# A change to a kernel

A Trainium2 kernel in raw Bass. Each change is traced through the code before it is run; then its result is given, and at the end why.

## The inputs

From the reference program:

~~~python
kernel_name = 'mk_xattn_seq_d1_seqx_r4_e9e1e8'
~~~

The reference program's inputs, by name, type and shape:

~~~text
x: float32 [4, 1024, 256]
ctx_1024: float32 [4, 77, 256]
L0_xattn_Wq: float32 [256, 256]
L0_xattn_Wkv: float32 [512, 256]
L0_xattn_Wo: float32 [256, 256]
L0_xattn_bo: float32 [256]
L0_xattn_ln_q_g: float32 [256]
L0_xattn_ln_q_b: float32 [256]
L0_xattn_ln_kv_g: float32 [256]
L0_xattn_ln_kv_b: float32 [256]
L0_xattn_W1: float32 [1024, 256]
L0_xattn_b1: float32 [1024]
L0_xattn_W2: float32 [256, 1024]
L0_xattn_b2: float32 [256]
~~~

## The kernel

This version passes the check below. Parts that the changes do not touch are left out, as marked.

~~~python
from contextlib import ExitStack
import concourse.bass as bass
from concourse import mybir
F32 = mybir.dt.float32
F32R = mybir.dt.float32r
ALU = mybir.AluOpType
ACT = mybir.ActivationFunctionType
AX = mybir.AxisListType
P = 128
B, NQ, NK, D = 4, 1024, 77, 256
H = 16
HD = D // H
DFF = 4 * D
C = 512
QT = C // P
KT = D // P
# ... lines 17 to 19 left out
HPT = P // HD
NP = H // 2
QPT = P // 32
PTR = 4
HALF = P // 2
SCALE = HD ** -0.5
EPS = 1e-5
GQ, BQ, GKV, BKV, B1 = 0, KT, 2 * KT, 3 * KT, 4 * KT
NPAR = 4 * KT + FT
# ... lines 29 to 32 left out
def known(c, *chunks):
    return isinstance(c[0], int) and c in chunks
def beyond_first(c, n, k):
    return upto(step(c, -1), n, k)
def upto(c, n, k=0):
    i, u = c
    return i * (2 * n) + (n * u + k)
def build(nc, x, ctx_in, wqT, wkvT, woT, w1T, w2T, params, bo_d, b2_d, out):
# ... lines 41 to 43 left out
    with es:
# ... lines 45 to 48 left out
        def f32(ap):
            return ap.bitcast(F32)
        wq = [sb(f"wq_{s}", [P, KT, D], F32R) for s in ("hi", "lo")]
# ... lines 52 to 54 left out
        par = sb("par", [P, NPAR])
# ... lines 56 to 58 left out
        ident = sb("ident", [P, P], F32R)
        head_mask = sb("head_mask", [P, HPT])
        pick = sb("pick", [P, NP])
        neg_half = sb("neg_half", [P, QT])
        eps = sb("eps", [P, QT])
        k_split = [sb(f"k_{s}", [P, KT, B * NK], F32R) for s in ("hi", "lo")]
        k_diag = sb("k_diag", [P, KT, HPT, NK], F32R)
        k_rows = sb("k_rows", [P, NP, B * NK])
        k_stack = sb("k_stack", [P, NP, NK], F32R)
        v_all = sb("v_all", [NK, B, D])
# ... lines 69 to 78 left out
        qt = [sb(f"qt_{s}", [P, KT, C], F32R) for s in ("hi", "lo")]
        q_stack = sb("q_stack", [P, NP, C], F32R)
        neg_max = sb("neg_max", [P, QT, H], F32R)
        max_inv = sb("max_inv", [3 * H, C], F32R)
        neg_max_t = max_inv[0:H, :]
        probs = sb("probs", [P, PTR, 2, C])
        o_raw = sb("o_raw", [P, QT, C])
        rsum = sb("rsum", [P, QT, H])
        o_nat = xn
        sums = sb("sums", [HALF, KT, HALF])
        inv = sb("inv", [HALF, KT, HALF])
        inv_rows = f32(max_inv[H:3 * H, :])
        x2 = [sb(f"x2_{u}", [P, QT, D]) for u in range(2)]
# ... lines 92 to 111 stand in the diff
        AB, CD = "AB", "CD"
        CD_BANKS = [BANK["C"], BANK["D"]]
        AB_BANKS = [BANK["A"], BANK["B"]]
        TURNED = [PAIR[0][:, 0, :], PAIR[1][:, 0, :]]
# ... lines 116 to 126 stand in the diff
            ot_ps rsum_ready o_nat_ready at_ps o_hi_ready o_lo_ready op_ps x2_ready
            s_half_ps max_half_ready x2t_ps x2_hi_ready x2_lo_ready x2b_ready h_ps h_full_ready h_hi_ready h_lo_ready
            y_ps y_ready inv_ready o_scaled""".split()
        S = {n: sem(n) for n in names}
        x_loaded = [sem(f"x_loaded_{u}") for u in range(2)]
        max_row_loaded = [sem(f"max_row_loaded_{g}") for g in range(NP)]
        sums_loaded, o_loaded, inv_rows_loaded, inv_loaded = (
            [sem(f"{n}_{t}") for t in range(KT)] for n in ("sums_loaded", "o_loaded", "inv_rows_loaded", "inv_loaded"))
# ... lines 135 to 151 stand in the diff
        def phases(eng, part1, part2):
            def phase(c, p=None):
# ... lines 154 to 164 left out
        def _(sp):
            sp.dma_start(xs[0][:], x_d[0]).then_inc(x_loaded[0], 16)
            sp.dma_start(wq_raw, wqT).then_inc(S["wq_loaded"], 16)
# ... lines 168 to 183 left out
            def spread_inv(c, t):
                sp.wait_ge(inv_rows_loaded[t], beyond_first(c, 32, 32))
                sp.dma_start(inv_all[t], inv_rows[H * t:H * t + H, :].unsqueeze(1).broadcast_to(
                    [H, HPT, C])).then_inc(inv_loaded[t], 16)
            def part1(core, down, nxt, prev):
# ... lines 189 to 196 left out
                if isinstance(i, int) and i * 2 + u == NC - 1:
                    for s in range(2):
                        q = slice(2 * s, 2 * s + 2)
                        sp.wait_ge(S["y_ready"], upto(down, 2, s + 1))
                        sp.dma_start(out_d[i * 2 + u][:, q, :], x2[u][:, q, :]).then_inc(out_stored[u], 16)
                else:
# ... lines 203 to 209 stand in the diff
                    gather_o(tail, 2)
                    rows_of_inv(tail, 0)
                    gather_o(tail, 3)
                    spread_inv(tail, 0)
                    rows_of_inv(tail, 1)
                    if front is None:
                        spread_inv(tail, 1)
# ... lines 217 to 249 stand in the diff
            sp.wait_ge(S["x2_ready"], upto(FIRST, 2, 2))
            sp.dma_start(xs[0][:], x_d[2]).then_inc(x_loaded[0], 16)
# ... lines 252 to 254 left out
            part2(SECOND, THIRD, FIRST, True)
            phases(sp, part1, part2)
            sp.wait_ge(out_stored[0], 16 * (NC // 2))
            sp.wait_ge(out_stored[1], 16 * (NC // 2) + 16)
# ... lines 259 to 265 stand in the diff
            pool.memset(v_ones[:], 1.0).then_inc(S["v_set"], 1)
# ... lines 267 to 279 stand in the diff
                                   pattern=[[0, NP]], channel_multiplier=1).then_inc(S[after], 1)
            pool.memset(f32(q_stack[:]), 0.0).then_inc(S["q_zeroed"], 1)
            pool.wait_ge(S["half_set"], 2)
            pool.wait_ge(S["ctx_mv"], B)
            pool.tensor_scalar(var_eps[0:NK, :], ctx_mv[:, :, 1], EPS, None, ALU.add).then_inc(S["ctx_var"], 1)
# ... lines 285 to 297 left out
            def lo(dst, raw, hi, ready, done):
                pool.wait_ge(S[ready], 1)
                pool.tensor_tensor(dst, raw, hi, ALU.subtract).then_inc(S[done], 1)
            def spread_keys(b, ts=(0, 1)):
                for t in ts:
                    kd = f32(k_split[0][:, t, bass.ds(b * NK, NK)])
                    pool.tensor_tensor(k_diag[:, t, :, :], kd.unsqueeze(1).broadcast_to([P, HPT, NK]),
                                       head_mask[:].unsqueeze(2).broadcast_to([P, HPT, NK]), ALU.mult
                                       ).then_inc(S["k_diag_ready"], 1)
            def choose_keys(b):
                pool.tensor_copy(k_stack[:], k_rows[:, :, bass.ds(b * NK, NK)]).then_inc(S["k_stack_ready"], 1)
            pool.wait_ge(S["ctx_rstd"], 1)
            norm(FIRST)
            pool.wait_ge(S["mask_ready"], 1)
# ... lines 312 to 315 left out
            pool.wait_ge(S["rstd_ready"], upto(SECOND, 1, 1))
            pool.wait_ge(S["xt_ps"], upto(FIRST, KT, KT))
# ... lines 318 to 330 stand in the diff
            lo(w2[1][:], w2_raw, f32(w2[0][:]), "w2_hi_ready", "w2_lo_ready")
            lo(w1[1][:], w1_raw, f32(w1[0][:]), "w1_hi_ready", "w1_lo_ready")
            def part1(core, down, nxt, prev):
# ... lines 334 to 336 left out
                if nxt is not None and nxt[1] == 0:
                    pool.wait_ge(S["s_ps"], upto(core, QT * KT, QT * KT))
                    spread_keys(nxt[0])
                    pool.wait_ge(S["st_ps"], upto(core, NP, NP))
                    choose_keys(nxt[0])
            def part2(tail, front, up, new_batch):
                if up is not None:
                    _, u = up
                    pool.wait_ge(S["x2t_ps"], upto(up, KT, KT))
                    pool.tensor_tensor(x2[u][:], x2[u][:], b2_row[:].unsqueeze(1).broadcast_to([P, QT, D]),
# ... lines 347 to 364 stand in the diff
            act.dma_start(b2_row[:], b2_d).then_inc(S["rows_loaded"], 16)
            def place_values(b):
                act.activation(v_ones[:, :, :, 0],
                               v_all[:, bass.ds(b, 1), :].rearrange("k o (h d) -> k (o h) d", d=HD), ACT.Copy
                               ).then_inc(S["v_ones_ready"], 1)
            def turned_hi(c, banks):
                for k in range(KT):
                    act.wait_ge(S["xt_ps"], upto(c, KT, k + 1))
                    act.activation(xt[0][:, k, :], banks[k], ACT.Copy).then_inc(S["xt_hi_ready"], 1)
            def queries_hi(c, banks):
                for t in range(KT):
                    act.wait_ge(S["q_ps"], upto(c, KT, t + 1))
                    act.activation(qt[0][:, t, :], banks[t], ACT.Identity, bias=q_bias[:, t:t + 1]
                                   ).then_inc(S["q_hi_ready"], 1)
            def turned_x2(c, banks):
# ... lines 380 to 393 stand in the diff
                               scale=par[:, GKV + k:GKV + k + 1], bias=par[:, BKV + k:BKV + k + 1]
                               ).then_inc(S["ctx_t_ready"], 1)
            turned_hi(FIRST, TURNED)
            for t in range(KT):
                act.wait_ge(S["kd_ps"], t + 1)
                act.activation(k_split[0][:, t, :], BANK[CD[t]][:, 0:B * NK], ACT.Copy
# ... lines 400 to 414 stand in the diff
                    act.wait_ge(S["pv_ps"], upto(core, QT, (g - PTR) // 2 + 1))
# ... lines 416 to 432 stand in the diff
                act.activation(o_raw[:, j, :], BANK[AB[j % 2]], ACT.Copy).then_inc(S["o_raw_ready"], 1)
            for w, raw, name in ((w2, w2_raw, "w2"), (w1, w1_raw, "w1")):
                act.wait_ge(S[name + "_loaded"], 16)
                act.activation(w[0][:], raw, ACT.Copy).then_inc(S[name + "_hi_ready"], 1)
            for k in range(KT):
                act.wait_ge(S["at_ps"], k + 1)
                act.activation(xt[0][:, k, :], BANK[AB[k]], ACT.Copy).then_inc(S["o_hi_ready"], 1)
# ... lines 440 to 474 left out
            def part2(tail, front, up, new_batch):
                if up is None:
                    return
                if front is not None:
                    turned_hi(front, TURNED)
                silu_of(up, 0, 1)
                if front is not None:
                    queries_hi(front, PROJ)
                if front is not None and new_batch:
                    act.wait_ge(S["pv_ps"], upto(tail, QT, QT))
                    place_values(front[0])
                silu_of(up, 2, 3, 4, 5)
                if tail is not None:
                    scaled_hi(tail, 0)
                silu_of(up, 6, 7)
                if tail is not None:
                    scaled_hi(tail, 1)
# ... lines 492 to 497 stand in the diff
            for b in range(B):
                dve.wait_ge(S["ctx_stats"], b + 1)
                dve.bn_aggr(ctx_mv[:, b, :], stats[0:NK, b, :]).then_inc(S["ctx_mv"], 1)
# ... lines 501 to 509 left out
            def normalise(c):
                _, u = c
                dve.wait_ge(S["rstd_ready"], upto(c, 1, 1))
                for q in range(QT):
                    dve.tensor_scalar(xn[:, q, :], xs[u][:, q, :], mv[:, q, 0:1], rstd[:, q:q + 1],
                                      ALU.subtract, ALU.mult).then_inc(S["xn_ready"], 1)
# ... lines 516 to 519 left out
            def queries_lo(c, banks, t):
                dve.wait_ge(S["q_hi_ready"], upto(c, KT, t + 1))
# ... lines 522 to 536 stand in the diff
            dve.wait_ge(S["ctx_rstd"], 1)
            for b in range(B):
                dve.tensor_scalar(ctx[:, b, :], ctx[:, b, :], ctx_mv[:, b, 0:1], ctx_rstd[:, b:b + 1],
                                  ALU.subtract, ALU.mult).then_inc(S["ctx_normed"], 1)
            normalise(FIRST)
            dve.wait_ge(S["qb_ps"], 1)
# ... lines 543 to 549 stand in the diff
                turned_lo(FIRST, TURNED, k)
            stats_of(SECOND)
            mean_var(SECOND)
            for t in range(KT):
# ... lines 554 to 565 stand in the diff
                t = slice(2 * g, 2 * g + 2)
                dve.wait_ge(S["h_full_ready"], upto(c, FT, 2 * g + 2))
                dve.tensor_copy(h[0][:, t, :], h_full[:, t, :]).then_inc(S["h_hi_ready"], 1)
                dve.wait_ge(S["h_hi_ready"], upto(c, FT // 2, g + 1))
                dve.tensor_tensor(h[1][:, t, :], h_full[:, t, :], f32(h[0][:, t, :]), ALU.subtract
                                  ).then_inc(S["h_lo_ready"], 1)
            def save_o(c, *js):
                if c is not None:
                    for j in js:
                        dve.wait_ge(S["pv_ps"], upto(c, QT, j + 1))
                        dve.tensor_copy(o_raw[:, j, :], BANK[AB[j % 2]]).then_inc(S["o_raw_ready"], 1)
            def invert_sums(c, t):
                dve.wait_ge(sums_loaded[t], beyond_first(c, 32, 32))
                dve.reciprocal(inv[:, t, :], sums[:, t, :]).then_inc(S["inv_ready"], 1)
            def scale_o(c, t):
                dve.wait_ge(o_loaded[t], beyond_first(c, 32, 32))
                dve.wait_ge(inv_loaded[t], beyond_first(c, 16, 16))
                dve.tensor_tensor(o_raw[:, 2 * t, :], o_all[t], inv_all[t], ALU.mult
                                  ).then_inc(S["o_scaled"], 1)
# ... lines 585 to 594 left out
            def o_lo(c, k):
                dve.wait_ge(S["o_hi_ready"], upto(c, KT, k + 1))
                dve.tensor_tensor(xt[1][:, k, :], AB_BANKS[k] if known(c, FIRST) else o_raw[:, 2 * k, :],
                                  f32(xt[0][:, k, :]), ALU.subtract).then_inc(S["o_lo_ready"], 1)
# ... lines 599 to 645 left out
                divide_o(q)
# ... lines 647 to 653 stand in the diff
            x2_lo(FIRST, CD_BANKS)
            save_o(SECOND, 1)
# ... lines 656 to 668 stand in the diff
                    if not late:
                        split_h(down, 2)
                    split_h(down, 3)
                    add_y(down, 0)
                    if late:
                        add_o(prev, AB_BANKS)
# ... lines 675 to 684 left out
                if nxt is not None:
                    mean_var(nxt)
                    normalise(nxt)
                save_o(core, 1)
                add_y(down, 0)
# ... lines 690 to 696 stand in the diff
                            turned_lo(front, TURNED, k)
                if up is not None:
                    split_h(up, 0)
                if tail is not None:
                    invert_sums(tail, 1)
                if front is not None:
                    for t in range(KT):
                        queries_lo(front, PROJ, t)
                    find_max(front, 0)
                    find_max(front, 1)
                if tail is not None:
                    scale_o(tail, 0)
                if front is not None:
                    find_max(front, 2)
                if tail is not None:
# ... lines 712 to 718 stand in the diff
                if tail is not None:
                    scale_o(tail, 1)
# ... lines 721 to 727 stand in the diff
            def turn(dst, src, n=P):
                return pe.transpose(dst, src, f32(ident[0:n, 0:n]))
            def keep_busy(bank, n):
                for _ in range(n):
                    turn(bank[:, 0:P], f32(ident[:]))
            pe.wait_ge(S["ident_ready"], 1)
            keep_busy(BANK["D"], 42)
            for k in range(KT):
                for b in range(B):
                    pe.wait_ge(S["ctx_normed"], b + 1)
                    last = turn(BANK[AB[k]][:, b * NK:(b + 1) * NK], ctx[:, b, k * P:(k + 1) * P], NK)
                last.then_inc(S["ctx_ps"], 1)
            def turn_x(c, banks, k):
                pe.wait_ge(S["xn_ready"], upto(c, QT, QT))
                for q in range(QT):
                    last = turn(banks[k][:, q * P:(q + 1) * P], xn[:, q, k * P:(k + 1) * P])
                last.then_inc(S["xt_ps"], 1)
            def project_q(c, banks, ts=(0, 1)):
                pe.wait_ge(S["xt_lo_ready"], upto(c, KT, KT))
                for t in ts:
                    for n, (w, a) in enumerate(SPLITS):
                        for k in range(KT):
                            last = pe.matmul(banks[t], wq[w][:, k, t * P:(t + 1) * P], xt[a][:, k, :],
# ... lines 751 to 755 left out
            def scores(c, q, new_batch, ts=(0, 1)):
                for t in ts:
                    if q > 0:
                        pe.wait_ge(S["max_ready"], upto(c, QT * KT, KT * (q - 1) + t + 1))
                    else:
                        if known(c, FIRST):
                            pe.wait_ge(S["q_hi_ready"], t + 1)
                        else:
                            pe.wait_ge(S["q_lo_ready"], upto(c, KT, t + 1))
                        if new_batch:
                            pe.wait_ge(S["k_diag_ready"], c[0] * KT + t + 1)
                    for a in range(2):
                        last = half_scores(PAIR[t][:, a, :], q, t, a)
                    last.then_inc(S["s_ps"], 1)
            def scores_by_bank(c, q, t):
                n = KT * q + t
                if n == 0:
                    pe.wait_ge(S["q_lo_ready"], upto(c, KT, KT))
                else:
                    pe.wait_ge(S["max_half_ready"], n)
                half_scores(CD_BANKS[0], q, t, 0).then_inc(S["s_half_ps"], 1)
# ... lines 777 to 814 stand in the diff
                if g == 0:
                    pe.wait_ge(S["q_stack_loaded"], upto(core, Q_DMAS * 16, Q_DMAS * 16))
                    if core[1] == 0:
                        pe.wait_ge(S["k_stack_ready"], core[0] + 1)
                if g >= 2:
                    pe.wait_ge(S["exp_ready"], upto(core, NP, g - 1))
# ... lines 821 to 839 stand in the diff
                        last = pe.matmul(PAIR[g][0:NK, e, :], ident[0:H, r:r + 1].broadcast_to([H, NK]), neg_max_t,
                                         start=False, stop=True, skip_group_check=True)
                    last.then_inc(S["st_ps"], 1)
            def up_tile(c, f):
# ... lines 844 to 851 left out
                for n, (w, a) in enumerate(SPLITS):
                    for k in range(KT):
                        last = pe.matmul(BANK[CD[f % 2]], w1[w][:, k, f * P:(f + 1) * P], x2t[a][:, k, :],
                                         start=(n == 0 and k == 0), stop=(n == 2 and k == KT - 1))
                last.then_inc(S["h_ps"], 1)
            def values(core, j):
# ... lines 858 to 864 left out
                for n in range(4):
                    last = pe.matmul(BANK[AB[j % 2]][32 * n:32 * n + 32, :],
# ... lines 867 to 870 left out
            def project_o(c, banks, halves=(0, 1)):
                pe.wait_ge(S["o_lo_ready"], upto(c, KT, KT))
                for s in halves:
                    for q in range(2):
                        m = 0
                        for a, w in SPLITS:
                            for k in range(KT):
                                last = pe.matmul(banks[s][:, q * D:(q + 1) * D],
# ... lines 879 to 881 left out
                    last.then_inc(S["op_ps"], 1)
            def turn_x2(c, banks):
                pe.wait_ge(S["x2_ready"], upto(c, 2, 2))
                _, u = c
                for k in range(KT):
                    for q in range(QT):
                        last = turn(banks[k][:, q * P:(q + 1) * P], x2[u][:, q, k * P:(k + 1) * P])
                    last.then_inc(S["x2t_ps"], 1)
            def turn_o(q):
                for j in range(QT):
# ... lines 892 to 914 stand in the diff
            pair_scores(FIRST, 4)
# ... lines 916 to 925 stand in the diff
            values(FIRST, 3)
            pe.wait_ge(S["o_raw_ready"], upto(FIRST, QT, QT))
            pe.wait_ge(S["exp_ready"], upto(FIRST, NP, NP))
# ... lines 929 to 936 left out
            for k in range(KT):
                for q in range(QT):
                    last = turn(AB_BANKS[k][:, q * P:(q + 1) * P], o_nat[:, q, k * P:(k + 1) * P])
# ... lines 940 to 946 stand in the diff
            pe.wait_ge(S["wo_lo_ready"], 1)
            project_o(FIRST, CD_BANKS, (0,))
            pair_scores(SECOND, 2)
            pair_scores(SECOND, 3)
            project_o(FIRST, CD_BANKS, (1,))
# ... lines 952 to 963 left out
            pe.wait_ge(S["exp_ready"], upto(SECOND, NP, NP))
            turn_x(THIRD, TURNED, 0)
            turn_x(THIRD, TURNED, 1)
            up_tile(FIRST, 3)
            project_q(THIRD, PROJ)
# ... lines 969 to 975 stand in the diff
                    for s in halves:
# ... lines 977 to 980 left out
                        for q in range(2):
                            for n, (a, w) in enumerate(SPLITS):
                                last = pe.matmul(BANK[CD[s]][:, q * D:(q + 1) * D],
# ... lines 984 to 986 left out
                        if f == FT - 1:
                            last.then_inc(S["y_ps"], 1)
# ... lines 989 to 1012 left out
            def part2(tail, front, up, new_batch):
                def up_tiles(*fs):
                    for f in fs:
                        if up is not None:
                            up_tile(up, f)
                if tail is None:
                    up_tiles(*range(FT))
                    return
                if front is None:
                    values(tail, 3)
                    up_tiles(*range(FT))
                    return
                pe.wait_ge(S["exp_ready"], upto(tail, NP, NP - 1))
                turn_x(front, TURNED, 0)
                values(tail, 3)
                pe.wait_ge(S["exp_ready"], upto(tail, NP, NP))
                turn_x(front, TURNED, 1)
                up_tiles(0, 1)
                project_q(front, PROJ)
                up_tiles(2, 3)
                scores(front, 0, new_batch)
                up_tiles(4)
                scores(front, 1, new_batch)
                up_tiles(5)
                scores(front, 2, new_batch)
# ... lines 1038 to 1044 stand in the diff
    import concourse.bacc as bacc
    from concourse.bass_utils import run_bass_kernel_spmd as run
# ... lines 1047 to 1066 left out
~~~

## The check

Each version is built for the chip and then run in the instruction-level simulator with its race detector on. The run must end, and the outputs must be finite and agree with the reference within bounds. A version can fail by a data race, a semaphore race, a deadlock, NaN or inf, wrong values, a read of memory that it has not written, or a refusal by the build. The simulator fills memory that was never written with NaN and refuses most reads of bytes that still belong to an earlier tile. The race detector takes semaphore waits and drains, with what follows from them, as order. Queue order serves between TensorE's matmuls and transposes, except in the row-tile case below; on another engine it does not order a compute instruction's write after an earlier compute instruction's read, whatever the distance. It also counts as data races, when nothing orders them, two engines on one PSUM bank and 32-partition quadrant, reads included; two matmuls from different row tiles of one tiling mode into one bank and quadrant; and two Pool instructions in which different Q7 cores both read or both write the same 16 partitions, the cores being counted from each operand's start partition. A wait on an engine's compute instruction covers its earlier compute instructions. Most reads of SBUF or PSUM bytes last written under another tensor's name are refused, padding included.

## Change 1, to the kernel above

~~~diff
--- before.py
+++ after.py
@@ -92,20 +92,20 @@
         x2t = [sb(f"x2t_{s}", [P, KT, C], F32R) for s in ("hi", "lo")]
         h_full = sb("h_full", [P, FT, C])
         h = [sb(f"h_{s}", [P, FT, C], F32R) for s in ("hi", "lo")]
-        q_stack_v = q_stack[:, :, :].rearrange("p (t g) n -> p t g n", t=KT)
+        q_stack_v = q_stack[:, :, :].rearrange("p (g t) n -> p g t n", t=KT)
         head_mask_v = head_mask[:].rearrange("p (e g) -> p e g", e=2)
-        k_rows_v = k_rows[:, :, :].rearrange("p (t g) n -> p t g n", t=KT)
         o_all = [h_full[:, 6, :], f32(h[1][:, 6, :])]
         inv_all = [h_full[:, 7, :], f32(h[1][:, 7, :])]
         w1_raw = h_full[:, 0:4, :].rearrange("p f n -> p (f n)").rearrange("p (k n) -> p k n", k=KT)
         w2_raw = h_full[:, 4:8, :].rearrange("p f n -> p (f n)").rearrange("p (f n) -> p f n", f=FT)
         pv_flat = probs[:, :, :, :].rearrange("p a b n -> p (a b n)")
-        wkv_raw = pv_flat[:, 0:1024].rearrange("p (k n) -> p k n", k=KT)
-        wq_raw = pv_flat[:, 1024:1536].rearrange("p (k n) -> p k n", k=KT)
-        wo_raw = pv_flat[:, 1536:2048].rearrange("p (k n) -> p k n", k=KT)
+        wkv_raw = x2[0][:, :, :].rearrange("p q d -> p (q d)").rearrange("p (k n) -> p k n", k=KT)
+        wq_raw = pv_flat[:, 3072:3584].rearrange("p (k n) -> p k n", k=KT)
+        wo_raw = pv_flat[:, 3584:4096].rearrange("p (k n) -> p k n", k=KT)
         or_flat = o_raw[:, :, :].rearrange("p a n -> p (a n)")
         ctx = or_flat[0:NK, 0:B * D].rearrange("p (b n) -> p b n", b=B)
         ctx_t = or_flat[:, B * D:B * D + KT * B * NK].rearrange("p (k n) -> p k n", k=KT)
+        wq_cols, wk_cols = x2[1][:, 0:KT, :], x2[1][:, KT:2 * KT, :]
         ps = es.enter_context(nc.psum_tensor("ps", [P, 8, 512], F32))
         PAIR = [ps[:, 0:2, :], ps[:, 2:4, :]]
         BANK = {"A": ps[:, 4, :], "B": ps[:, 5, :], "C": ps[:, 6, :], "D": ps[:, 7, :]}
@@ -116,11 +116,11 @@
         PROJ = [PAIR[0][:, 1, :], PAIR[1][:, 1, :]]
         OT = [BANK["A"], BANK["B"], PAIR[1][:, 0, :], PAIR[1][:, 1, :]]
         names = """ctx_loaded wkv_loaded wq_loaded wo_loaded w1_loaded w2_loaded par_loaded rows_loaded
-            ident_zeroed ident_ready mask_set mask_low mask_ready q_zeroed pick_zeroed pick_low pick_ready pick_spread half_set
+            ident_zeroed wq_cols_ready wk_cols_ready ident_ready mask_ready q_zeroed pick_zeroed pick_low pick_ready pick_spread half_set
             v_set ctx_stats ctx_mv ctx_var ctx_rstd ctx_normed ctx_ps ctx_t_ready
             kd_ps kd_hi_ready kd_lo_ready vd_ps v_ready qb_ps qb_ready wq_hi_ready wq_lo_ready
             wo_hi_ready wo_lo_ready w1_hi_ready w1_lo_ready w2_hi_ready w2_lo_ready
-            k_first_loaded k_rest_loaded k_diag_ready k_stack_ready v_ones_ready
+            k_loaded k_diag_ready k_stack_ready v_ones_ready
             stats_ready mv_ready var_ready rstd_ready xn_ready xbo_ready
             xt_ps xt_hi_ready xt_lo_ready q_ps q_hi_ready q_lo_ready q_stack_loaded
             s_ps max_ready mt_ps mt_ready st_ps exp_ready pv_ps o_raw_ready
@@ -135,17 +135,19 @@
         out_stored = [sem(f"out_stored_{u}") for u in range(2)]
         block = es.enter_context(nc.Block())
         FIRST = (0, 0)
-        Q_DMAS = 3 * QPT
+        Q_DMAS = 3 * KT
         SPLITS = ((0, 0), (0, 1), (1, 0))
         def stacked(r):
             return slice(r, P, 4)
         def stack_keys(eng, r, source, loaded):
-            for g in range(QPT):
-                eng.dma_start(k_rows_v[stacked(r), :, g, :], f32(k_split[source][32 * g:32 * g + 32, :, :])
-                              ).then_inc(S[loaded], 16)
-        def stack_queries(eng, r, s, g):
-            eng.dma_start(f32(q_stack_v[stacked(r), :, g, :]), f32(qt[s][32 * g:32 * g + 32, :, :])
+            eng.dma_start(k_rows[stacked(r), :, :], f32(k_split[source][:, :, :])).then_inc(S[loaded], 16)
+        def stack_queries(eng, r, s, t):
+            eng.dma_start(f32(q_stack_v[stacked(r), :, t, :]), f32(qt[s][:, t, :])
                           ).then_inc(S["q_stack_loaded"], 16)
+        def slot(g):
+            return g % QPT * KT + g // QPT
+        def interleaved(ap, j, g):
+            return ap.rearrange(f"p (t {j} {g}) -> p t g j", t=KT, **{g: QPT})
         SECOND = (0, 1)
         THIRD = (1, 0)
         SENT = 2
@@ -203,7 +205,7 @@
                     sp.wait_ge(S["y_ready"], upto(down, 2, 2))
                     sp.dma_start(out_d[i * 2 + u], x2[u][:]).then_inc(out_stored[u], 16)
             def send_max(c, g):
-                sp.dma_start(f32(q_stack[3:P:HALF, g, :]), f32(neg_max_t[g:H:NP, :])
+                sp.dma_start(f32(q_stack[3:P:HALF, slot(g), :]), f32(neg_max_t[g:H:NP, :])
                              ).then_inc(max_row_loaded[g], 16)
             def part2(tail, front, up, new_batch):
                 if tail is not None:
@@ -217,33 +219,40 @@
                 if front is None:
                     return
                 sp.wait_ge(S["st_ps"], upto(tail, NP, NP))
-                for r, s, ready in ((0, 0, "q_hi_ready"), (2, 0, "q_hi_ready"), (1, 1, "q_lo_ready")):
-                    sp.wait_ge(S[ready], upto(front, KT, KT))
-                    for g in range(QPT):
-                        stack_queries(sp, r, s, g)
-                    if r == 0:
-                        spread_inv(tail, 1)
+                for t in range(KT):
+                    sp.wait_ge(S["q_hi_ready"], upto(front, KT, t + 1))
+                    stack_queries(sp, 0, 0, t)
+                    stack_queries(sp, 2, 0, t)
+                spread_inv(tail, 1)
+                for t in range(KT):
+                    sp.wait_ge(S["q_lo_ready"], upto(front, KT, t + 1))
+                    stack_queries(sp, 1, 1, t)
                 sp.wait_ge(S["mt_ready"], upto(front, 1, 1))
                 for g in range(NP):
                     send_max(front, g)
             sp.wait_ge(S["pick_spread"], 1)
             sp.wait_ge(S["kd_hi_ready"], KT)
-            stack_keys(sp, 0, 0, "k_first_loaded")
-            stack_keys(sp, 1, 0, "k_first_loaded")
+            stack_keys(sp, 0, 0, "k_loaded")
+            stack_keys(sp, 1, 0, "k_loaded")
+            sp.wait_ge(S["kd_lo_ready"], KT)
+            stack_keys(sp, 2, 1, "k_loaded")
             sp.wait_ge(S["q_zeroed"], 1)
-            for r, s, ready in ((0, 0, "q_hi_ready"), (1, 1, "q_lo_ready")):
-                sp.wait_ge(S[ready], upto(FIRST, KT, KT))
-                for g in range(QPT):
-                    stack_queries(sp, r, s, g)
+            for t in range(KT):
+                sp.wait_ge(S["q_hi_ready"], t + 1)
+                stack_queries(sp, 0, 0, t)
+                stack_queries(sp, 2, 0, t)
+            for t in range(KT):
+                sp.wait_ge(S["q_lo_ready"], t + 1)
+                stack_queries(sp, 1, 1, t)
             sp.wait_ge(S["mt_ready"], upto(FIRST, 1, 1))
             for g in range(SENT, NP):
                 send_max(FIRST, g)
             sp.wait_ge(S["q_hi_ready"], upto(SECOND, KT, KT))
             sp.wait_ge(S["q_lo_ready"], upto(SECOND, KT, KT))
-            for g in range(QPT):
-                sp.wait_ge(S["st_ps"], upto(FIRST, NP, QPT + g + 1))
+            for t in range(KT):
+                sp.wait_ge(S["st_ps"], upto(FIRST, NP, QPT * (t + 1)))
                 for r, s in ((0, 0), (2, 0), (1, 1)):
-                    stack_queries(sp, r, s, g)
+                    stack_queries(sp, r, s, t)
             sp.wait_ge(S["mt_ready"], upto(SECOND, 1, 1))
             for g in range(SENT, NP):
                 send_max(SECOND, g)
@@ -259,7 +268,6 @@
         @block.gpsimd
         def _(pool):
             pool.memset(f32(ident[:]), 0.0).then_inc(S["ident_zeroed"], 1)
-            pool.memset(head_mask[:], 1.0).then_inc(S["mask_set"], 1)
             pool.memset(pick[:], 0.0).then_inc(S["pick_zeroed"], 1)
             pool.memset(neg_half[:], -0.5).then_inc(S["half_set"], 1)
             pool.memset(eps[:], EPS).then_inc(S["half_set"], 1)
@@ -267,13 +275,6 @@
             pool.wait_ge(S["ident_zeroed"], 1)
             pool.affine_select(out=ident[:], in_=f32(ident[:]), compare_op=ALU.not_equal, fill=1.0, base=0,
                                pattern=[[-1, P]], channel_multiplier=1).then_inc(S["ident_ready"], 1)
-            pool.wait_ge(S["mask_set"], 1)
-            pool.affine_select(out=head_mask_v, in_=head_mask_v, compare_op=ALU.is_ge, fill=0.0, base=0,
-                               pattern=[[-HD, 2], [-2 * HD, QPT]], channel_multiplier=1).then_inc(S["mask_low"], 1)
-            pool.wait_ge(S["mask_low"], 1)
-            pool.affine_select(out=head_mask_v, in_=head_mask_v, compare_op=ALU.is_ge, fill=0.0,
-                               base=HD - 1, pattern=[[HD, 2], [2 * HD, QPT]], channel_multiplier=-1
-                               ).then_inc(S["mask_ready"], 1)
             for e, before, after in ((0, "pick_zeroed", "pick_low"), (1, "pick_low", "pick_ready")):
                 pool.wait_ge(S[before], 1)
                 pool.affine_select(out=pick[:], in_=pick[:], compare_op=ALU.not_equal, fill=1.0, base=-(HALF * e + 3),
@@ -318,13 +319,9 @@
             for q in range(QT):
                 pool.tensor_scalar(xn[:, q, :], xs[1][:, q, :], mv[:, q, 0:1], rstd[:, q:q + 1],
                                    ALU.subtract, ALU.mult).then_inc(S["xn_ready"], 1)
-            pool.wait_ge(S["pick_spread"], 1)
-            pool.wait_ge(S["kd_lo_ready"], KT)
-            stack_keys(pool, 2, 1, "k_rest_loaded")
+            pool.wait_ge(S["k_loaded"], 48)
+            choose_keys(0)
             lo(wo[1][:], wo_raw, f32(wo[0][:]), "wo_hi_ready", "wo_lo_ready")
-            pool.wait_ge(S["k_first_loaded"], 2 * QPT * 16)
-            pool.wait_ge(S["k_rest_loaded"], QPT * 16)
-            choose_keys(0)
             pool.wait_ge(S["rows_loaded"], 32)
             add_bo(FIRST)
             add_bo(SECOND)
@@ -347,18 +344,21 @@
                                        ALU.add).then_inc(S["x2b_ready"], 1)
             pool.wait_ge(S["s_ps"], upto(SECOND, QT * KT, QT * KT))
             spread_keys(1)
+            part2(SECOND, THIRD, FIRST, True)
             pool.wait_ge(S["st_ps"], upto(SECOND, NP, NP))
             choose_keys(1)
             pool.wait_ge(S["xn_ready"], upto(SECOND, QT, QT))
             norm(THIRD)
             add_bo(THIRD)
-            part2(SECOND, THIRD, FIRST, True)
             phases(pool, part1, part2)
         @block.scalar
         def _(act):
             act.dma_start(ctx, ctx_in.rearrange("b k d -> k b d")).then_inc(S["ctx_loaded"], 16)
             act.dma_start(par[:], params).then_inc(S["par_loaded"], 16)
             act.dma_start(wkv_raw, wkvT).then_inc(S["wkv_loaded"], 16)
+            act.wait_ge(S["pick_ready"], 1)
+            act.activation(k_rows[:], pick[:].unsqueeze(2).broadcast_to([P, NP, B * NK]), ACT.Copy
+                           ).then_inc(S["pick_spread"], 1)
             act.wait_ge(S["ctx_loaded"], 16)
             act.dma_start(wo_raw, woT).then_inc(S["wo_loaded"], 16)
             act.dma_start(bo_row[:], bo_d).then_inc(S["rows_loaded"], 16)
@@ -380,14 +380,19 @@
                 for k in range(KT):
                     act.wait_ge(S["x2t_ps"], upto(c, KT, k + 1))
                     act.activation(x2t[0][:, k, :], banks[k], ACT.Copy).then_inc(S["x2_hi_ready"], 1)
-            act.wait_ge(S["pick_ready"], 1)
-            act.activation(k_rows[:], pick[:].unsqueeze(2).broadcast_to([P, NP, B * NK]), ACT.Copy
-                           ).then_inc(S["pick_spread"], 1)
+            def interleave(ready, cols, raw):
+                for k in range(KT):
+                    act.activation(interleaved(cols[:, k, :], "j", "g"), interleaved(raw[:, k, 0:D], "g", "j"), ACT.Copy
+                                   ).then_inc(S[ready], 1)
+            act.wait_ge(S["wq_loaded"], 16)
+            interleave("wq_cols_ready", wq_cols, wq_raw)
             act.wait_ge(S["par_loaded"], 16)
-            act.wait_ge(S["wq_loaded"], 16)
+            act.wait_ge(S["wq_cols_ready"], KT)
             for k in range(KT):
-                act.activation(wq[0][:, k, :], wq_raw[:, k, :], ACT.Copy, scale=par[:, GQ + k:GQ + k + 1]
+                act.activation(wq[0][:, k, :], wq_cols[:, k, :], ACT.Copy, scale=par[:, GQ + k:GQ + k + 1]
                                ).then_inc(S["wq_hi_ready"], 1)
+            act.wait_ge(S["wkv_loaded"], 16)
+            interleave("wk_cols_ready", wk_cols, wkv_raw)
             for k in range(KT):
                 act.wait_ge(S["ctx_ps"], k + 1)
                 act.activation(ctx_t[:, k, :], BANK[AB[k]][:, 0:B * NK], ACT.Identity,
@@ -400,15 +405,11 @@
                                ).then_inc(S["kd_hi_ready"], 1)
             act.wait_ge(S["qb_ready"], 1)
             queries_hi(FIRST, AB_BANKS)
-            act.wait_ge(S["q_zeroed"], 1)
-            act.wait_ge(S["q_hi_ready"], upto(FIRST, KT, KT))
-            for g in range(QPT):
-                stack_queries(act, 2, 0, g)
             act.wait_ge(S["wo_loaded"], 16)
             act.activation(wo[0][:], wo_raw, ACT.Copy).then_inc(S["wo_hi_ready"], 1)
             def projected_v(b):
                 act.wait_ge(S["vd_ps"], b + 1)
-                act.activation(v_all[:, b, :], BANK[AB[b % 2]][0:NK, 0:D], ACT.Copy).then_inc(S["v_ready"], 1)
+                act.activation(v_all[:, b, :], AB_BANKS[b == 1][0:NK, 0:D], ACT.Copy).then_inc(S["v_ready"], 1)
             def exps(core, g):
                 act.wait_ge(S["st_ps"], upto(core, NP, g + 1))
                 if g >= PTR:
@@ -416,17 +417,19 @@
                 act.activation(probs[0:NK, g % PTR, :, :], PAIR[g % 2][0:NK], ACT.Exp, scale=SCALE
                                ).then_inc(S["exp_ready"], 1)
             projected_v(0)
-            projected_v(1)
             act.wait_ge(S["v_set"], 1)
             act.wait_ge(S["v_ready"], 1)
             place_values(0)
+            projected_v(1)
             turned_hi(SECOND, CD_BANKS)
             projected_v(2)
-            projected_v(3)
-            act.wait_ge(S["wq_lo_ready"], KT)
-            act.wait_ge(S["wo_lo_ready"], 1)
+            act.wait_ge(S["wq_cols_ready"], KT)
             for g in range(NP):
+                if g == PTR - 1:
+                    act.wait_ge(S["wo_lo_ready"], 1)
                 exps(FIRST, g)
+                if g == 1:
+                    projected_v(3)
             act.wait_ge(S["o_raw_ready"], upto(FIRST, QT, 2))
             for j in (2, 3):
                 act.wait_ge(S["pv_ps"], upto(FIRST, QT, j + 1))
@@ -492,6 +495,9 @@
             phases(act, part1, part2)
         @block.vector
         def _(dve):
+            dve.wait_ge(S["ident_ready"], 1)
+            dve.tensor_reduce(head_mask_v, f32(ident[:]).rearrange("p (e d g) -> p e g d", e=2, g=QPT), AX.X, ALU.max
+                              ).then_inc(S["mask_ready"], 1)
             dve.wait_ge(S["ctx_loaded"], 16)
             for b in range(B):
                 dve.bn_stats(stats[0:NK, b, :], ctx[:, b, :]).then_inc(S["ctx_stats"], 1)
@@ -522,15 +528,15 @@
                 dve.scalar_tensor_tensor(out=qt[1][:, t, :], in0=banks[t], scalar=q_bias[:, t:t + 1],
                                          in1=f32(qt[0][:, t, :]), op0=ALU.add, op1=ALU.subtract
                                          ).then_inc(S["q_lo_ready"], 1)
-            def find_max(c, q):
-                for t in range(KT):
+            def find_max(c, q, ts=(0, 1)):
+                for t in ts:
                     dve.wait_ge(S["s_ps"], upto(c, QT * KT, KT * q + t + 1))
                     dve.tensor_reduce(neg_max[:, q, :].rearrange("p (a h) -> p a h", a=2)[:, :, QPT * t:QPT * t + QPT],
                                       PAIR[t][:, :, 0:HPT // 2 * NK].rearrange("p a (h k) -> p a h k", k=NK),
                                       AX.X, ALU.max, negate=True).then_inc(S["max_ready"], 1)
-            def turned_max(c):
+            def turned_max(c, bank):
                 dve.wait_ge(S["mt_ps"], upto(c, 1, 1))
-                dve.tensor_copy(neg_max_t, TURNED[0][0:H, :]).then_inc(S["mt_ready"], 1)
+                dve.tensor_copy(neg_max_t, bank[0:H, :]).then_inc(S["mt_ready"], 1)
             dve.wait_ge(S["ctx_mv"], B)
             stats_of(FIRST)
             mean_var(FIRST)
@@ -543,7 +549,7 @@
             dve.tensor_copy(q_bias[:], PROJ[1][:, 0:KT]).then_inc(S["qb_ready"], 1)
             for k in range(KT):
                 dve.wait_ge(S["wq_hi_ready"], k + 1)
-                dve.scalar_tensor_tensor(out=wq[1][:, k, :], in0=wq_raw[:, k, :], scalar=par[:, GQ + k:GQ + k + 1],
+                dve.scalar_tensor_tensor(out=wq[1][:, k, :], in0=wq_cols[:, k, :], scalar=par[:, GQ + k:GQ + k + 1],
                                          in1=f32(wq[0][:, k, :]), op0=ALU.mult, op1=ALU.subtract
                                          ).then_inc(S["wq_lo_ready"], 1)
             for k in range(KT):
@@ -554,12 +560,12 @@
                 dve.wait_ge(S["kd_hi_ready"], t + 1)
                 dve.tensor_tensor(k_split[1][:, t, :], BANK[CD[t]][:, 0:B * NK], f32(k_split[0][:, t, :]),
                                   ALU.subtract).then_inc(S["kd_lo_ready"], 1)
-            find_max(FIRST, 0)
             for t in range(KT):
+                find_max(FIRST, 0, (t,))
                 queries_lo(FIRST, AB_BANKS, t)
             for q in range(1, QT):
                 find_max(FIRST, q)
-            turned_max(FIRST)
+            turned_max(FIRST, BANK["B"])
             def split_h(c, g):
                 if g == 0 and not known(c, FIRST):
                     dve.wait_ge(S["y_ps"], upto(step(c, -1), 2, 2))
@@ -647,7 +653,7 @@
             find_max_by_bank(SECOND, 3, 0)
             find_max_by_bank(SECOND, 3, 1)
             o_lo(FIRST, 0)
-            turned_max(SECOND)
+            turned_max(SECOND, BANK["C"])
             o_lo(FIRST, 1)
             add_o(FIRST, CD_BANKS)
             save_o(SECOND, 0)
@@ -656,13 +662,27 @@
             stats_of(THIRD)
             dve.wait_ge(S["xn_ready"], upto(SECOND, QT, QT))
             mean_var(THIRD)
+            dve.wait_ge(S["at_ps"], KT)
+            normalise(THIRD)
             save_o(SECOND, 2)
             invert_sums(SECOND, 0)
-            dve.wait_ge(S["at_ps"], KT)
-            normalise(THIRD)
             save_o(SECOND, 3)
             for k in range(KT):
                 turned_lo(THIRD, TURNED, k)
+            for t in range(KT):
+                queries_lo(THIRD, PROJ, t)
+            find_max(THIRD, 0)
+            split_h(FIRST, 0)
+            invert_sums(SECOND, 1)
+            find_max(THIRD, 1)
+            scale_o(SECOND, 0)
+            find_max(THIRD, 2)
+            o_lo(SECOND, 0)
+            find_max(THIRD, 3)
+            turned_max(THIRD, TURNED[0])
+            scale_o(SECOND, 1)
+            o_lo(SECOND, 1)
+            split_h(FIRST, 1)
             def part1(core, down, nxt, prev):
                 late = prev is not None
                 if core is None:
@@ -690,7 +710,7 @@
                 add_y(down, 1)
                 invert_sums(core, 0)
             def part2(tail, front, up, new_batch):
-                if tail is not None and not known(tail, SECOND):
+                if tail is not None:
                     for k in range(KT):
                         save_o(tail, 2 + k)
                         if front is not None:
@@ -712,7 +732,7 @@
                     o_lo(tail, 0)
                 if front is not None:
                     find_max(front, 3)
-                    turned_max(front)
+                    turned_max(front, TURNED[0])
                 if tail is not None and front is None:
                     split_h(up, 1)
                     split_h(up, 2)
@@ -721,7 +741,6 @@
                     o_lo(tail, 1)
                 if up is not None and (tail is None or front is not None):
                     split_h(up, 1)
-            part2(SECOND, THIRD, FIRST, True)
             phases(dve, part1, part2)
         @block.tensor
         def _(pe):
@@ -777,38 +796,38 @@
                 if n > 0:
                     pe.wait_ge(S["max_ready"], upto(c, QT * KT, n))
                 half_scores(CD_BANKS[1], q, t, 1).then_inc(S["s_ps"], 1)
-            def turn_max(c):
+            def turn_max(c, bank):
                 pe.wait_ge(S["max_ready"], upto(c, QT * KT, QT * KT))
                 for q in range(QT):
-                    last = pe.transpose(TURNED[0][0:H, q * P:(q + 1) * P].bitcast(F32R), neg_max[:, q, :],
+                    last = pe.transpose(bank[0:H, q * P:(q + 1) * P].bitcast(F32R), neg_max[:, q, :],
                                         ident[:])
                 last.then_inc(S["mt_ps"], 1)
-            pe.wait_ge(S["wq_loaded"], 16)
+            pe.wait_ge(S["wq_cols_ready"], KT)
             pe.wait_ge(S["par_loaded"], 16)
             for t in range(KT):
                 for k in range(KT):
-                    last = pe.matmul(PROJ[1][:, t:t + 1], wq_raw[:, k, t * P:(t + 1) * P],
+                    last = pe.matmul(PROJ[1][:, t:t + 1], wq_cols[:, k, t * P:(t + 1) * P],
                                      par[:, BQ + k:BQ + k + 1], start=(k == 0), stop=(k == KT - 1))
             last.then_inc(S["qb_ps"], 1)
             keep_busy(BANK["D"], 6)
             for k in range(KT):
                 turn_x(FIRST, TURNED, k)
             pe.wait_ge(S["ctx_t_ready"], KT)
-            pe.wait_ge(S["wkv_loaded"], 16)
+            pe.wait_ge(S["wk_cols_ready"], KT)
             for t in range(KT):
                 for k in range(KT):
-                    last = pe.matmul(BANK[CD[t]][:, 0:B * NK], wkv_raw[:, k, t * P:(t + 1) * P], ctx_t[:, k, :],
+                    last = pe.matmul(BANK[CD[t]][:, 0:B * NK], wk_cols[:, k, t * P:(t + 1) * P], ctx_t[:, k, :],
                                      start=(k == 0), stop=(k == KT - 1))
                 last.then_inc(S["kd_ps"], 1)
             pe.wait_ge(S["wq_lo_ready"], KT)
             project_q(FIRST, AB_BANKS)
-            def project_v(b):
+            def project_v(b, bank):
                 if b >= 2:
-                    pe.wait_ge(S["v_ready"], b - 1)
+                    pe.wait_ge(S["v_ready"], 1 if b == 2 else 3)
                 else:
                     pe.wait_ge(S["q_lo_ready"], upto(FIRST, KT, b + 1))
                 for k in range(KT):
-                    last = pe.matmul(BANK[AB[b % 2]][0:NK, 0:D], ctx_t[:, k, b * NK:(b + 1) * NK],
+                    last = pe.matmul(bank[0:NK, 0:D], ctx_t[:, k, b * NK:(b + 1) * NK],
                                      wkv_raw[:, k, D:2 * D], start=(k == 0), stop=(k == KT - 1))
                 last.then_inc(S["vd_ps"], 1)
             def pair_scores(core, g):
@@ -821,19 +840,19 @@
                 pe.wait_ge(max_row_loaded[g], upto(core if g >= SENT else step(core, -2), 16, 16))
                 for e in range(2):
                     half = slice(HALF * e, HALF * e + HALF)
-                    last = pe.matmul(PAIR[g % 2][0:NK, e, :], k_stack[half, g, :], q_stack[half, g, :],
+                    last = pe.matmul(PAIR[g % 2][0:NK, e, :], k_stack[half, slot(g), :], q_stack[half, slot(g), :],
                                      start=True, stop=True, tile_position=(HALF * e, 0))
                 last.then_inc(S["st_ps"], 1)
             def first_pairs(core):
                 pe.wait_ge(S["q_stack_loaded"], upto(core, Q_DMAS * 16, Q_DMAS * 16))
                 if core[1] == 0:
                     pe.wait_ge(S["k_stack_ready"], core[0] + 1)
-                pe.wait_ge(S["mt_ready"], upto(core, 1, 1))
                 for g in range(SENT):
                     for e in range(2):
                         half = slice(HALF * e, HALF * e + HALF)
-                        pe.matmul(PAIR[g][0:NK, e, :], k_stack[half, g, :], q_stack[half, g, :],
+                        pe.matmul(PAIR[g][0:NK, e, :], k_stack[half, slot(g), :], q_stack[half, slot(g), :],
                                   start=True, stop=False, tile_position=(HALF * e, 0), skip_group_check=True)
+                pe.wait_ge(S["mt_ready"], upto(core, 1, 1))
                 for g in range(SENT):
                     for e in range(2):
                         r = NP * e + g
@@ -892,23 +911,23 @@
                     last = turn(OT[q][:, j * P:(j + 1) * P], o_raw[:, j, q * P:(q + 1) * P])
                 last.then_inc(S["ot_ps"], 1)
             scores(FIRST, 0, True)
-            scores(FIRST, 1, True)
-            project_v(0)
-            scores(FIRST, 2, True, (0,))
-            project_v(1)
-            scores(FIRST, 2, True, (1,))
-            for k in range(KT):
-                if k == 0:
-                    pe.wait_ge(S["kd_lo_ready"], KT)
-                turn_x(SECOND, CD_BANKS, k)
+            scores(FIRST, 1, True, (0,))
+            project_v(0, BANK["A"])
+            scores(FIRST, 1, True, (1,))
+            project_v(1, BANK["B"])
+            scores(FIRST, 2, True)
+            pe.wait_ge(S["kd_lo_ready"], KT)
+            turn_x(SECOND, CD_BANKS, 0)
             scores(FIRST, 3, True)
-            project_v(2)
-            turn_max(FIRST)
-            project_v(3)
+            turn_x(SECOND, CD_BANKS, 1)
+            project_v(2, BANK["A"])
+            pe.wait_ge(S["v_ready"], 2)
+            turn_max(FIRST, BANK["B"])
             first_pairs(FIRST)
             project_q(SECOND, CD_BANKS, (0,))
             pair_scores(FIRST, 2)
             pair_scores(FIRST, 3)
+            project_v(3, BANK["A"])
             project_q(SECOND, CD_BANKS, (1,))
             pe.wait_ge(S["v_ready"], B)
             values(FIRST, 0)
@@ -916,10 +935,10 @@
             pair_scores(FIRST, 5)
             scores_by_bank(SECOND, 0, 0)
             values(FIRST, 1)
+            pair_scores(FIRST, 6)
             scores_by_bank(SECOND, 0, 1)
-            pair_scores(FIRST, 6)
+            pair_scores(FIRST, 7)
             scores_by_bank(SECOND, 1, 0)
-            pair_scores(FIRST, 7)
             values(FIRST, 2)
             scores_by_bank(SECOND, 1, 1)
             scores_by_bank(SECOND, 2, 0)
@@ -940,7 +959,7 @@
                 last.then_inc(S["at_ps"], 1)
             scores_by_bank(SECOND, 3, 1)
             keep_busy(PAIR[0][:, 1, :], 6)
-            turn_max(SECOND)
+            turn_max(SECOND, BANK["C"])
             keep_busy(PAIR[1][:, 0, :], 4)
             first_pairs(SECOND)
             pe.wait_ge(S["max_ready"], upto(SECOND, QT * KT, QT * KT))
@@ -969,7 +988,7 @@
             for q in range(QT):
                 up_tile(FIRST, 4 + q)
                 scores(THIRD, q, True)
-            turn_max(THIRD)
+            turn_max(THIRD, TURNED[0])
             def part1(core, down, nxt, prev):
                 late = prev is not None
                 def down_tile(f, halves=(0, 1)):
@@ -1038,7 +1057,7 @@
                 up_tiles(6)
                 scores(front, 3, new_batch)
                 up_tiles(7)
-                turn_max(front)
+                turn_max(front, TURNED[0])
             phases(pe, part1, part2)
 def kernel(**inputs):
     import numpy as np
~~~

### Trace

1. The diff in order.
 - Views: `q_stack_v` becomes (g t). `wkv_raw` moves to x2[0], `wq_raw`/`wo_raw` move to probs 3072:4096, and `wq_cols`/`wk_cols` are new in x2[1].
 - Semaphores: `wq_cols_ready`, `wk_cols_ready` and `k_loaded` are added; the two mask semaphores and the two k ones go.
 - DMAs: `Q_DMAS` is 6; `stack_keys`/`stack_queries` move whole 128-row blocks; `slot` and `interleaved` are new.
 - SP: sends per t; key lows move to SP.
 - Pool: the mask code is removed, choose_keys(0) comes earlier, part2 comes earlier.
 - ACT: the pick spread comes earlier, the interleaves are added, the projected_v order and exps guards change.
 - DVE: builds head_mask, splits find_max per t, gives turned_max a bank, unrolls the SECOND/THIRD phase.
 - PE: project_v, turn_max, first_pairs and the score order change.

2. Layout. A head's features in tile t sat at 32g+j; the new column is 4j+g. A flattened DMA of `qt[s][:, t, :]` sends row 4j+g to partition index j of `stacked(r)`, group g, hence slot 2g+t. `slot(g)` for head group G = 4t+g gives g*2+t: G=0→0, G=4→1, G=7→7. For the keys, [128,2,308] flattens into [32,8,308] with the same slot 2g+t. Partition halves e=j//16 survive. `send_max`, `pair_scores` and `first_pairs` all use `slot(g)`. The key pick rows (3 and 67) are alike for every slot. The layout agrees.

3. Are unequal DMA shapes legal? The kept `spread_inv` sends a [16,8,512] source into a [128,512] destination, so unequal shapes with equal counts occur in a passing line. Each new SBUF operand as written keeps partitions in dim 0.

4. Mask. `"p (e d g) -> p e g d"`, e=2, g=4, so d=16. The maximum of ident over d is 1 exactly when p = 64e+4d+g, the new position of that head. Output [P,2,4] matches the reduced input. DVE waits `ident_ready`; Pool waits `mask_ready`.

5. `interleaved`. The output call ("j","g") gives "p (t j g) -> p t g j" with g=4, so [P,2,4,32], steps 128,1,4. The input call ("g","j") gives "(t g j)" with `**{g: QPT}` setting j=4, so g=32 and the shape is [P,2,32,4]. Are the values wrong? The input names its own contiguous order, so its stream is columns 0..255; element 32g+j of each tile lands at output 4j+g, which is the wanted permutation. Equal counts of 256 give right data if each operand walks its own pattern, as the Trainium skill's SBUF page describes operands (a start and step/count pairs each). Whether the builder insists on equal shapes for an activation is not shown. This stays an open risk of refusal, with no value fault.

6. Raw buffers. ACT waits `wq_loaded`, interleaves, waits `wq_cols_ready` 2, then scales. DVE's low split follows `wq_hi_ready`, which covers the earlier ACT interleave. PE waits `wq_cols_ready` and `wk_cols_ready`; the latter follows ACT's `wkv_loaded` wait, so it also orders PE's read of the V half. x2[0] and x2[1] keep their names. add_bo's body is left out; the printed later steps (`x2_ready` gating the xs[0] reload) point to x2[0] being filled by add_o, after op_ps and so after project_v(3) on PE.

7. probs. wq_raw and wo_raw lie in slot 3 (1024 elements per slot). Does exps(FIRST,3) overwrite a pending read? `wq_cols_ready` is waited before the loop, and `if g == PTR - 1` waits `wo_lo_ready`, which itself follows `wo_hi_ready`. Both raw regions are dead by then.

8. Keys. ACT spreads pick after `pick_ready`, SP waits `pick_spread`, then three DMAs add 48 to `k_loaded`; Pool waits the full 48, so no partial count serves. Pool thereby also follows the pick write. `kd_lo_ready` comes from DVE without needing choose_keys.

9. Query counts. FIRST: 2×2+2 = 6 DMAs, all on SP; ACT's share is removed. SECOND: 2×3 = 6. part2: 6. Waits are 96 per core. For SECOND, t=0 slots are those of G=0..3, guarded by st_ps 8+... in core order: `upto(FIRST, NP, QPT * (t + 1))` is 4, then 8. These cover exactly the readers.

10. V banks. project_v 0,1,2,3 use A,B,A,A. `AB_BANKS[b == 1]` agrees. project_v(0) and (1) wait `q_lo_ready` 1 and 2; (2) waits v_ready 1; (3) waits 3. turn_max(FIRST) into B waits v_ready 2. values(FIRST,0) waits v_ready 4; values(FIRST,1) reuses B after PE's `mt_ready` wait in first_pairs.

11. A cycle at projected_v(3)? ACT runs exps 0, 1, then waits vd_ps 4. PE reaches project_v(3) after pair_scores(3), needing exp_ready 2, which exps 0 and 1 give. No cycle. exps(5) needs pv_ps 1, before pair_scores(7) on PE, so swapping pair_scores(6) with a bank score is harmless.

12. FIRST's maxima. DVE does max t=0, q_lo 0, max t=1, q_lo 1. PE's first scores use `q_hi_ready`, so s_ps 1 and 2 come without q_lo. project_v(0) needs q_lo 1, then scores(1,t=1) needs max 2. The order is consistent.

13. first_pairs before `mt_ready`: it overwrites PAIR after turn_max waited all eight max_ready. For SECOND, exp_ready FIRST 8 was waited. The OT copies were read by divide_o; PE then transposes o_nat, which that DVE work writes, though the waiting line is left out. SECOND's turned max sits in C: scores there are covered by max_ready 16, and project_o(FIRST) waits o_lo 2, behind turned_max on DVE.

14. Does Pool's earlier part2 deadlock? It waits x2t_ps FIRST; DVE's x2_lo(FIRST) comes before normalise(THIRD), so that work cannot itself await rstd THIRD on DVE. choose_keys(1) then needs st_ps SECOND 8; pair_scores(SECOND,7) needs exps through 5, hence pv_ps 1, not save_o(SECOND,2). normalise(THIRD), now ahead of save_o 2, still waits `at_ps` 2 before reusing xn/o_nat.

15. DVE's unrolled phase. split_h(FIRST,0) and invert_sums(SECOND,1) sit after find_max 0. PE's scores(THIRD,1) needs max 0 only; split_h needs silu 0,1, which ACT issues before queries_hi. scale_o(1) needs spread_inv(1), sent by SP after q_hi only, so it does not wait for q_lo or the maximum. o_lo(0) before find_max 3 needs ACT's scaled_hi(0) after silu 5, and up_tile 5 precedes scores(THIRD,1). Each of the seven old steps occurs once.

16. Weighing. Counts, banks and buffer reuse close. The riskiest new access is the ACT interleave of differing shapes: its stream order gives the right columns, ordered by `act.wait_ge(S["wq_cols_ready"], KT)`. If a shape check exists, refusal is the first failure; nothing printed shows such a check. The forecast is a pass, with refusal as the main alternative.

Verdict before the run: it passes the check (chance of passing: 66 in 100).

### Result

The version passed the check.

## Why change 1 passed

A near version failed with a data race:

~~~text
PsumBankConflict: PSUM bank conflict (core 0): DVE READ(ps) and the earlier PE WRITE(ps) both use PSUM bank 0, partitions 0-31, and nothing orders them: the earlier instruction is PE instruction #116 and engine DVE is only synchronized with PE instructions through #106.
Prior Instruction I-1988 :  PE Matmult out=[dt.float32@ps_set:[[4096, 128], [1, 128]]] in=[dt.float32@ident_set:[[128, 128], [1, 128]], dt.float32@ident_set:[[128, 128], [1, 128]]] start_tensor_calc=True stop_tensor_calc=True is_transpose=True tile_size=(128, 128) tile_position=(0, 0) 
[cut]
~~~

From that version to this one:

~~~diff
--- before.py
+++ after.py
@@ -654,5 +654,5 @@
             find_max_by_bank(SECOND, 3, 1)
             o_lo(FIRST, 0)
-            turned_max(SECOND, TURNED[0])
+            turned_max(SECOND, BANK["C"])
             o_lo(FIRST, 1)
             add_o(FIRST, CD_BANKS)
@@ -922,5 +922,4 @@
             turn_x(SECOND, CD_BANKS, 1)
             project_v(2, BANK["A"])
-            keep_busy(PAIR[0][:, 0, :], 2)
             pe.wait_ge(S["v_ready"], 2)
             turn_max(FIRST, BANK["B"])
@@ -961,5 +960,5 @@
             scores_by_bank(SECOND, 3, 1)
             keep_busy(PAIR[0][:, 1, :], 6)
-            turn_max(SECOND, TURNED[0])
+            turn_max(SECOND, BANK["C"])
             keep_busy(PAIR[1][:, 0, :], 4)
             first_pairs(SECOND)
~~~

It could most easily have broken in bank 0, where FIRST's last scores await their maximum. `find_max(FIRST, 3)` reads `PAIR[0]`. In the passing version, PE's next write there after `scores(FIRST, 3, True)` is in `first_pairs(FIRST)`. `turn_max(FIRST, BANK["B"])` comes before it and waits `max_ready` for `QT * KT` = 8, so every read has ended.

The near version put `keep_busy(PAIR[0][:, 0, :], 2)` before that wait. Its message shows a PE transpose of `ident` by `ident` into bank 0, and only that call fits. Counting one matmul per `half_scores` (body left out), #106 is the t=0 score of q=3 and #116 the second of the two transposes. The reader, not named, is therefore very likely `find_max(FIRST, 3)` at t=0.

The rule, from the check and the Trainium skill's PSUM page, is that two engines on one bank and quadrant need an order, reads included.

The other two hunks matter too. With `first_pairs` now writing `PAIR` before `mt_ready`, SECOND's turned maximum in `TURNED[0]` would be overwritten while DVE may still read it. `BANK["C"]` avoids this (that fault alone: not run).

On a chip. No chip run of this version is shown, and a pass in the simulator leaves that open.

The trace in hindsight. Step 13 decided it: it named `turn_max`'s wait for eight `max_ready` before PE overwrites `PAIR`, and C for SECOND. Step 16 ranked the interleave as riskiest instead; the near failure was in bank 0.

Step 9's "st_ps 8+..." is false: the waits are 4 and 8, as its own next words give. Step 15's "seven old steps" is false for the unrolled phase: it has thirteen calls, the query loop counted once; seven are only the split, invert, scale and `o_lo` calls.

The pass settles step 5's doubt: the build takes the unequal activation shapes. Step 6 on `x2[0]` inferred from left-out bodies, and step 13's OT reuse and step 14's part2 rest partly on left-out lines.

To carry over. When filler transposes or early-started matmuls are moved ahead of a wait, check for each target PSUM bank that the last reader on another engine is covered by a wait already passed, not by one that comes just after.
